# A change to a kernel

A Trainium2 kernel in raw Bass. Each change is traced through the code before it is run; then its result is given, and at the end why.

## The inputs

From the reference program:

~~~python
kernel_name = 'mk_rec_standalone_d1_rec_r8_2362e5'
_drawn_inputs = setup_inputs
def setup_inputs(seed: int=0):
    np.random.seed(seed)
    _w = jnp.asarray
    def _rec_inputs():
        import jax
        import jax.numpy as jnp
        _rk = jax.random.key(seed)
        r_x = 8.71811e-05 + 1.00005 * jax.random.normal(jax.random.fold_in(_rk, 1), (512, 39, 16), jnp.float32)
        return r_x
    r_x = _rec_inputs()
    def _L0_rec_setup():
        import jax, jax.numpy as jnp
        import numpy as np
        B, F, D = (1024, 39, 16)
        HIDDEN = [128, 128, 128]
        def _cin(x, Ws, bs):
            F0 = x.shape[1]
            h = x
            outs = []
            n = len(Ws)
            for i, (W, b) in enumerate(zip(Ws, bs)):
                L = W.shape[-1]
                Fk = h.shape[1]
                Wr = W.reshape(F0, Fk, L)
                z = jnp.einsum('bfd,bgd->bfgd', x, h)
                cur = jax.nn.relu(jnp.einsum('bfgd,fgl->bld', z, Wr) + b[None, :, None])
                if i != n - 1:
                    h = cur[:, :L // 2]
                    direct = cur[:, L // 2:]
                else:
                    direct = cur
                outs.append(direct)
            return jnp.concatenate(outs, axis=1).sum(-1)
        key = jax.random.key(seed)
        ks = jax.random.split(key, 8)
        x = jax.random.normal(ks[0], (B, F, D), dtype=jnp.float32)
        field_nums = [F]
        Ws, bs = ([], [])
        for i, L in enumerate(HIDDEN):
            fan_in = field_nums[0] * field_nums[-1]
            lim = np.sqrt(6.0 / fan_in)
            Ws.append(jax.random.uniform(ks[1 + i], (fan_in, L), jnp.float32, -lim, lim))
            bs.append(jnp.zeros((L,), jnp.float32))
            field_nums.append(L // 2)
        return {'x': x, 'W0': Ws[0], 'W1': Ws[1], 'W2': Ws[2], 'b0': bs[0], 'b1': bs[1], 'b2': bs[2]}
    _L0_rec_all = _L0_rec_setup()
    _L0_rec_in = {k: v for k, v in _L0_rec_all.items() if k in ('W0', 'W1', 'W2', 'b0', 'b1', 'b2')}
    del _L0_rec_all
    return {'r_x': r_x, 'L0_rec_W0': _L0_rec_in['W0'], 'L0_rec_W1': _L0_rec_in['W1'], 'L0_rec_W2': _L0_rec_in['W2'], 'L0_rec_b0': _L0_rec_in['b0'], 'L0_rec_b1': _L0_rec_in['b1'], 'L0_rec_b2': _L0_rec_in['b2']}
def setup_inputs(seed=0):
    import zlib
    import numpy as np
    out = dict(_drawn_inputs(seed))
    spreads = {'L0_rec_b0': (0.0, 0.1), 'L0_rec_b1': (0.0, 0.1), 'L0_rec_b2': (0.0, 0.1)}
    factors = {}
    for name, (base, spread) in spreads.items():
        noise = np.random.default_rng([zlib.crc32(name.encode()), seed]).standard_normal(out[name].shape)
        drawn = base * np.exp(spread * noise) if base else spread * noise
        out[name] = jnp.asarray(drawn.astype(out[name].dtype))
    for name, factor in factors.items():
        out[name] = (out[name] * factor).astype(out[name].dtype)
    return out
~~~

## The kernel

This version passes the check below. Lines that stand in the diff are not repeated here, as marked.

~~~python
from contextlib import ExitStack
import concourse.bass as bass
from concourse import mybir
F32 = mybir.dt.float32
F32R = mybir.dt.float32r
ALU = mybir.AluOpType
ACT = mybir.ActivationFunctionType
P = 128
B = 512
D = 16
F = 39
L = 128
H = L // 2
GROUP = 2
# ... lines 15 to 27 stand in the diff
ORDER = [*range(8), 9, 8]
STEPS = ([(1, g, 0) for g in ORDER] + [(2, g, -1) for g in ORDER[TAIL:]]
         + [(0, g, 1) for g in range(4)] + [(2, g, 0) for g in ORDER[:TAIL]])
# ... lines 31 to 45 stand in the diff
def tally(counts):
    total, at = 0, {}
    for i in range(-1, D + 1):
# ... lines 49 to 55 stand in the diff
        return (i - STEADY) * each + at[STEADY, s]
    return after
groups_over = tally(lambda v, p, n: 1)
vect_over = tally(lambda v, p, n: int(v > 0))
pool_over = tally(lambda v, p, n: int(p > 0))
rounded_over = tally(lambda v, p, n: int(v + p > 0))
# ... lines 62 to 80 stand in the diff
STAGED = WIDE * (B // L)
def stage_at(layer, t):
    if layer < 2:
        return (2 + layer) * TILES[0] + t
    return 4 * STAGED + t if t < GROUP * TAIL else 3 * STAGED + t - GROUP * TAIL
assert stage_at(1, TILES[1]) <= 3 * STAGED >= stage_at(0, 0) + STAGED
W2_ORDER = [*ORDER[TAIL:], *ORDER[:TAIL]]
def pair_rows():
    owner = [p % Q if p < 3 * Q and p % Q < SPARE else None for p in range(P)]
    rest = [f for f in range(SPARE, F) for _ in range(3)]
    rest += range(SPARE, SPARE + sum(f is None for f in owner) - len(rest))
    rest = iter(sorted(rest))
    owner = [next(rest) if f is None else f for f in owner]
    wanted = [6 * owner.count(f) + (f < SPARE) - 1 for f in range(F)]
    has = [{(f + s) % F for s in range(1, F // 2 + 1)} for f in range(F)]
    for short in range(F):
        while len(has[short]) < wanted[short]:
            came, todo = {short: None}, [short]
            for v in todo:
                for u in range(F):
                    if u not in came and v in has[u]:
                        came[u] = v
                        todo.append(u)
            u = next(u for u in todo if len(has[u]) > wanted[u])
            while came[u] is not None:
                has[u].remove(came[u])
                has[came[u]].add(u)
                u = came[u]
    partner = [{} for _ in range(P)]
    for f in range(F):
        gs = [f, *sorted(has[f])]
        for p in (p for p in range(P) if owner[p] == f):
            for t in range(6):
                partner[p][t] = gs.pop()
        if f < SPARE:
            g = gs.pop()
            for k in range(3):
                partner[f + k * Q][6] = g
        assert not gs
    return owner, partner
def cin_kernel(nc, x3_rows, xr_rows, x_rows, w0a, w0b, w1, w1n, w2, w2n, b, ident_dram, out):
    with ExitStack() as ctx:
        def sb(name, shape, dt):
            return ctx.enter_context(nc.sbuf_tensor(name, shape, dt))
        def pb(name, shape):
            return ctx.enter_context(nc.psum_tensor(name, shape, F32))
        def sem(name):
            return ctx.enter_context(nc.semaphore(name))
        xb = [sb(f"xb{k}", [P, TILES[1], B], F32) for k in range(2)]
        xr = sb("xr", [P, TILES[0], B], F32)
        x3 = sb("x3", [P, B], F32)
# ... lines 132 to 138 stand in the diff
        direct01 = sb("direct01", [P, B], F32)
        direct2 = sb("direct2", [P, B], F32)
        sum01 = sb("sum01", [P, B], F32)
        sum2 = sb("sum2", [P, B], F32)
        bias = sb("bias", [P, 3], F32)
        less = sb("less", [P, 3], F32)
        ident = sb("ident", [P, P], F32)
        acc = {n: pb(f"acc{n}", [P, B]) for n in (0, 1, 2)}
        h = {1: pb("h_in1", [P, B]), 2: pb("h_in2", [P, B]), 0: pb("x3p", [P, B])}
# ... lines 148 to 160 stand in the diff
        vect_split, pool_split = sem("vect_split"), sem("pool_split")
        group_used = sem("group_used")
        h_ready = {1: sem("h1_ready"), 2: sem("h2_ready")}
        acc_read = {n: sem(f"acc{n}_read") for n in (0, 1, 2)}
        added01, added2 = sem("added01"), sem("added2")
        blank_ready, cleared, less_ready = sem("blank_ready"), sem("cleared"), sem("less_ready")
        turned, out_done = sem("turned"), sem("out_done")
        out_ready = [sem(f"out_ready{k}") for k in range(3)]
        turned2 = [acc[2], h[2]]
        out_rows = xr[:, 0:2, :].rearrange("p a (k c) -> p (a k) c", c=2 * L)
        half_rows = B // P // 2
        block = ctx.enter_context(nc.Block())
        @block.sync
        def _(sp):
            wide = XLOAD * GROUP
# ... lines 176 to 184 stand in the diff
                first, last = (i == 0, i == D - 2) if isinstance(i, int) else (False, False)
# ... lines 186 to 200 stand in the diff
                    elif g < TAIL:
                        sp.wait_ge(z_made, groups_over(i - 1, STEP[2, g]))
# ... lines 203 to 212 stand in the diff
            def load_native(layer, w_native):
                at, n = NATIVE[layer, NATIVE_OF[layer][0]], len(NATIVE_OF[layer])
# ... lines 215 to 225 stand in the diff
                load_x(0, 0, q)
            load_weights(1, w1, *W1_HALVES[1], w1_in[1])
            load_x(0, 0, 2)
            sp.wait_ge(x3_ready, 1)
# ... lines 230 to 238 stand in the diff
                load_weights(2, w2, t0, t1, w2_in)
            load_native(1, w1n)
            load_native(2, w2n)
            sp.dma_start(ident[:], ident_dram).then_inc(ident_in, 16)
            iteration(0, 0)
            with sp.Fori(0, (D - 4) // 2) as pair:
                iteration(2 * pair + 1, 1)
                iteration(2 * pair + 2, 0)
            iteration(D - 3, 1)
            iteration(D - 2, 0)
            rows = out.rearrange("(k p) c -> p k c", p=P)
            sp.wait_ge(out_ready[0], 1)
            sp.dma_start(rows[:, :, 0:L], out_rows[:, :, 0:L]).then_inc(out_done, 16)
            for n in range(2):
                k0, k1 = half_rows * n, half_rows * (n + 1)
                sp.wait_ge(out_ready[n + 1], 1)
                sp.dma_start(rows[:, k0:k1, L:2 * L], out_rows[:, k0:k1, L:2 * L]).then_inc(out_done, 16)
            sp.wait_ge(out_done, 48)
        @block.vector
        def _(dve):
            def make(i, s, par):
                layer, g, off = STEPS[s]
# ... lines 261 to 271 stand in the diff
                    nth = (i + off) // 2 if isinstance(i, int) else (i + off - (par + off) % 2) // 2
# ... lines 273 to 299 stand in the diff
                for s in steps_of(i):
# ... lines 301 to 306 stand in the diff
            dve.memset(sum01[:], 0.0).then_inc(cleared, 1)
            dve.memset(sum2[:], 0.0).then_inc(cleared, 1)
            folded, first = stage_at(0, 0), STEP[0, 0]
            make(-1, first, 1)
            dve.wait_ge(w0_in, 32)
            for t0, t1 in ((0, GROUP), (GROUP, TILES[0])):
                dve.tensor_tensor(stage[:, folded + t0:folded + t1, :], stage[:, t0:t1, :],
                                  stage[:, TILES[0] + t0:TILES[0] + t1, :], ALU.add).then_inc(w0_folded, 1)
            for s in range(first + 1, first + 4):
                make(-1, s, 1)
            iteration(0, 0)
            with dve.Fori(0, (D - 4) // 2) as pair:
                iteration(2 * pair + 1, 1)
                iteration(2 * pair + 2, 0)
            iteration(D - 3, 1)
            iteration(D - 2, 0)
            iteration(D - 1, 1)
            iteration(D, 0)
            dve.wait_ge(group_used, groups_over(D - 1, A_LAST))
            dve.wait_ge(added01, D)
            dve.scalar_tensor_tensor(sum01[H:L, :], acc[1][H:L, :], less[H:L, 1:2], sum01[H:L, :],
                                     ALU.max, ALU.add).then_inc(added01, 1)
            dve.wait_ge(group_used, groups_over(D - 1, B_LAST))
            dve.wait_ge(added2, D - 1)
            dve.scalar_tensor_tensor(sum2[:], acc[2][:], less[:, 2:3], sum2[:], ALU.max, ALU.add).then_inc(added2, 1)
            dve.wait_ge(added2, D)
            dve.wait_ge(group_used, groups_over(D, B_LAST))
            for n in range(2):
                cols = slice(B // 2 * n, B // 2 * (n + 1))
                dve.scalar_tensor_tensor(sum2[:, cols], acc[0][:, cols], less[:, 2:3], sum2[:, cols],
                                         ALU.max, ALU.add).then_inc(added2, 1)
            dve.wait_ge(turned, 2)
            dve.tensor_copy(out_rows[:, 0:half_rows, L:2 * L],
                            turned2[0][:, 0:B // 2].rearrange("p (k c) -> p k c", c=L)).then_inc(out_ready[1], 1)
        @block.scalar
        def _(act):
            def round_weights(layer, groups):
                for g in groups:
                    v, p, _ = MIX[layer][g]
                    if v + p:
                        at = SPLIT[layer, GROUP * g]
                        s0 = stage_at(layer, GROUP * g)
                        act.activation(wh[:, at:at + v + p, :], stage[:, s0:s0 + v + p, :], ACT.Copy).then_inc(w_rounded, 1)
            def round_products(i, s):
                v, p, _ = mix(i, s)
                rw, slot, k = P, slot_of(i, s), v + p
                if k == 0:
                    return
                if not (isinstance(i, int) and groups_over(i, s) <= RING):
                    act.wait_ge(group_used, groups_over(i, s) - RING)
# ... lines 357 to 362 stand in the diff
                    act.wait_ge(added01, i + 1)
                if h_free is not None:
                    act.wait_ge(z_made, h_free)
                for half in range(2):
                    act.activation(h[layer + 1][half * H:(half + 1) * H, :], acc[layer][0:H, :], ACT.Relu,
                                   bias=bias[0:H, layer:layer + 1]).then_inc(h_ready[layer + 1], 1)
                if layer == 1 and isinstance(i, int) and i == D - 1:
                    return
                act.activation(direct, acc[layer][H:L, :], ACT.Relu,
                               bias=bias[H:L, layer:layer + 1]).then_inc(acc_read[layer], 1)
            def relu_last(i):
                act.wait_ge(group_used, groups_over(i, B_LAST))
                act.wait_ge(added2, i)
                act.activation(direct2[:], acc[2][:], ACT.Relu, bias=bias[:, 2:3]).then_inc(acc_read[2], 1)
            def copy_x3(i, g_done):
                act.wait_ge(x3_in, 16 * (i + 3))
# ... lines 379 to 385 stand in the diff
                        relu_out(1, i, None if number and i < 1 else groups_over(i, B_LAST),
                                 groups_over(i, A_LAST), direct01[H:L, :])
                    if s == B_LAST + LAG[2] and not (number and (i < 1 or i == D - 1)):
                        relu_last(i)
# ... lines 390 to 395 stand in the diff
                        act.wait_ge(w2_in, 16 * len(W2_HALVES))
                        round_weights(2, W2_ORDER)
# ... lines 398 to 407 stand in the diff
                act.activation(h[1][half * H:(half + 1) * H, :], acc[0][0:H, :], ACT.Relu,
                               bias=bias[0:H, 0:1]).then_inc(h_ready[1], 1)
            act.wait_ge(cleared, 1)
            act.activation(sum01[0:H, :], acc[0][H:L, :], ACT.Relu, bias=bias[H:L, 0:1]).then_inc(acc_read[0], 1)
            copy_x3(-1, groups_over(-1, C_LAST))
# ... lines 413 to 426 stand in the diff
            act.wait_ge(turned, 3)
            act.activation(out_rows[:, half_rows:2 * half_rows, L:2 * L],
# ... lines 429 to 443 stand in the diff
                    if r0:
                        if parts:
                            pool.wait_ge(w_split[layer], parts)
                        pool.tensor_tensor(wh[r0:r1, k, :], stage[r0:r1, s0 + t, :], wh[r0:r1, k, :].bitcast(F32),
# ... lines 448 to 458 stand in the diff
                rw, slot = P, slot_of(i, s)
                if p == 0:
                    return
                pool.wait_ge(zh_ready, rounded_over(i, s))
# ... lines 463 to 468 stand in the diff
                pool.tensor_tensor(sum2[:], sum2[:], direct2[:], ALU.add).then_inc(added2, 1)
            def add_first(i):
                pool.wait_ge(acc_read[1], i + 1)
# ... lines 472 to 488 stand in the diff
            pool.wait_ge(less_ready, 1)
# ... lines 490 to 503 stand in the diff
        def _(pe):
            def group(i, s):
                layer, g, off = STEPS[s]
                v, p, _ = mix(i, s)
                slot, n = slot_of(i, s), tiles_of(layer, g)
                number = isinstance(i, int)
                into = acc[0] if layer == 2 and number and i + off == D - 1 else acc[layer]
                first, last = g == 0, s in (A_LAST, B_LAST, C_LAST)
                if first:
                    before_it = i + 1 if layer == 0 else i
                    if into is not acc[layer]:
                        pe.wait_ge(acc_read[0], D)
                    elif not (number and before_it < 1):
                        pe.wait_ge(acc_read[layer], before_it)
                if from_stage(i, s):
                    if layer == 0:
                        pe.wait_ge(w0_folded, 1 if g == 0 else 2)
                    elif layer == 1:
# ... lines 522 to 530 stand in the diff
                        pe.wait_ge(z_made, groups_over(i, s))
                    elif k == 0 and v:
                        pe.wait_ge(vect_split, vect_over(i, s))
                    elif k == 0:
                        pe.wait_ge(pool_split, pool_over(i, s))
                    t = GROUP * g + k
                    d = P
                    if from_stage(i, s):
                        d = Q if (layer, t) == (0, 6) else H if layer and t == HALF else P
                        terms = [(stage[0:d, stage_at(layer, t), :], z[0:d, slot, k, :])]
                    elif k >= v + p:
                        terms = [(wn[0:d, NATIVE[layer, t], :], z[0:d, slot, k, :])]
                    else:
                        at = SPLIT[layer, t]
                        hi, lo = zh[0:d, zh_at(slot) + k, :], zl[0:d, slot, k, :]
                        if (layer, t) == (0, 6):
                            terms = [(wh[:, at, :], zh[:, zh_at(slot) + k, :])]
                        elif layer and t == HALF:
                            terms = [(wh[:, at, :], hi), (wh[:, at, :], lo)]
                        else:
                            terms = [(wh[0:d, at, :], hi), (wl[0:d, at, :], hi), (wh[0:d, at, :], lo)]
                    for m, (w, zz) in enumerate(terms):
# ... lines 553 to 579 stand in the diff
                mm = pe.transpose(acc[1][:, k * L:(k + 1) * L], sum01[:, k * P:(k + 1) * P], ident[:])
            mm.then_inc(turned, 1)
            for n in range(2):
                pe.wait_ge(added2, D + 1 + n)
                for k in range(half_rows):
                    at = (half_rows * n + k) * P
                    mm = pe.transpose(turned2[n][:, k * L:(k + 1) * L], sum2[:, at:at + P], ident[:])
                mm.then_inc(turned, 1)
def kernel(**inputs):
    import numpy as np
    import concourse.bacc as bacc
    from concourse.bass_utils import run_bass_kernel_spmd
    xd = np.ascontiguousarray(inputs["r_x"]).transpose(2, 1, 0)
    xr_rows = np.zeros((D, P, TILES[0], B), xd.dtype)
    x3_rows = np.zeros((D, P, B), xd.dtype)
    owner, partner = pair_rows()
    for p in range(P):
        x3_rows[:, p] = xd[:, owner[p]]
        for t, g in partner[p].items():
            xr_rows[:, p, t] = xd[:, g]
    wide = XLOAD * GROUP
    x_rows = np.stack([xd[:, 0:F:2], xd[:, [*range(1, F, 2), F - 1]]], axis=1)
    x_rows = x_rows.reshape(D, 2, TILES[1] // wide, wide, B).transpose(0, 2, 1, 3, 4)
    x_rows = np.repeat(x_rows, H, axis=2)
    w0 = np.ascontiguousarray(inputs["L0_rec_W0"])
    w0a = np.zeros((P, TILES[0], L), w0.dtype)
    w0b = np.zeros((P, TILES[0], L), w0.dtype)
    for p in range(P):
        for t, g in partner[p].items():
            w0a[p, t] = w0[owner[p] * F + g]
            if g != owner[p]:
                w0b[p, t] = w0[g * F + owner[p]]
    wt = {}
    for n in (1, 2):
        w = np.ascontiguousarray(inputs[f"L0_rec_W{n}"])
        w = np.concatenate([w, w[(F - 1) * H:]]).reshape(TILES[n], P, L).transpose(1, 0, 2)
        wt[f"w{n}"], wt[f"w{n}n"] = w, w[:, NATIVE_OF[n]]
    arrays = {"x3_rows": x3_rows, "xr_rows": xr_rows, "x_rows": x_rows, "w0a": w0a, "w0b": w0b, **wt,
# ... lines 618 to 624 stand in the diff
    cin_kernel(nc, *args)
    return run_bass_kernel_spmd(nc, [arrays], core_ids=[0]).results[0]["out"]
~~~

## The check

Each version is built for the chip and then run in the instruction-level simulator with its race detector on. The run must end, and the outputs must be finite and agree with the reference within bounds. A version can fail by a data race, a semaphore race, a deadlock, NaN or inf, wrong values, a read of memory that it has not written, or a refusal by the build. The simulator fills memory that was never written with NaN and refuses most reads of bytes that still belong to an earlier tile. The race detector takes semaphore waits and drains, with what follows from them, as order. Queue order serves between TensorE's matmuls and transposes, except in the row-tile case below; on another engine it does not order a compute instruction's write after an earlier compute instruction's read, whatever the distance. It also counts as data races, when nothing orders them, two engines on one PSUM bank and 32-partition quadrant, reads included; two matmuls from different row tiles of one tiling mode into one bank and quadrant; and two Pool instructions in which different Q7 cores both read or both write the same 16 partitions, the cores being counted from each operand's start partition. A wait on an engine's compute instruction covers its earlier compute instructions. Most reads of SBUF or PSUM bytes last written under another tensor's name are refused, padding included.

## Change 1, to the kernel above

~~~diff
--- before.py
+++ after.py
@@ -15,13 +15,13 @@
 XLOAD = 2
 SPARE = F * (F + 1) // 2 - 6 * P
 TILES = {0: 7, 1: 20, 2: 20}
-RING = 8
-LAG = {0: 5, 1: 7, 2: 7}
+RING = 7
+LAG = {0: 5, 1: 9, 2: 7}
 Q = P // 4
-VV, PP, PN, V1 = (2, 0, 0), (0, 2, 0), (0, 1, 1), (1, 0, 0)
-PS = PP
-MIX = {0: [VV, PN, PP, V1],
-       1: [VV, PN, PP, PN, VV, PN, PP, PN, PN, PS],
+VV, PP, PN, VN, V1 = (2, 0, 0), (0, 2, 0), (0, 1, 1), (1, 0, 1), (1, 0, 0)
+PS, EARLY = PP, None
+MIX = {0: [EARLY, EARLY, EARLY, V1],
+       1: [VV, PN, PP, PN, VV, PN, PP, PN, PP, PS],
        2: [PP, PN, VV, PN, PP, PN, VV, PN, PN, PS]}
 HALF = F // 2
 TAIL = 6
@@ -31,15 +31,31 @@
 STEP = {(layer, g): s for s, (layer, g, _) in enumerate(STEPS)}
 A_LAST, B_LAST, C_LAST = STEP[1, ORDER[-1]], STEP[2, ORDER[-1]], STEP[0, 3]
 STEADY = 1
-assert len(STEPS) % RING == 0
+EARLY_GROUPS = 3
+EARLY_TILES = EARLY_GROUPS * GROUP
+IN_RING = [s for s, (layer, g, _) in enumerate(STEPS) if MIX[layer][g] is not EARLY]
+assert len(IN_RING) % RING == 0
+MADE_AFTER = {19: 0, 1: 1, 10: 2}
+ADDED_AFTER = {21: 0, 2: 1, 11: 2}
+USED_AT = {4: 0, 12: 1, 17: 2}
+def early_of(i, k, made):
+    return EARLY_GROUPS * (i if made and k == 0 else i - 1) + k
+def early_buffer(par, k, made):
+    return par if (k == 1 or (made and k == 0)) else 1 - par
+def early_count(i, par, k):
+    return (early_of(i, k, False) - early_buffer(par, k, False)) // 2 + 1
+def early_due(i, k, made):
+    if not isinstance(i, int):
+        return True
+    return 0 <= i <= D - 3 if made and k == 0 else 1 <= i <= D - 2
 def steps_of(i):
     if not isinstance(i, int):
-        return list(range(len(STEPS)))
-    return [s for s, (_, _, off) in enumerate(STEPS) if 0 <= i + off < D]
+        return IN_RING
+    return [s for s, (_, _, off) in enumerate(STEPS) if 0 <= i + off < D and (i < 1 or s in IN_RING)]
 def tiles_of(layer, g):
     return min(GROUP, TILES[layer] - GROUP * g)
 def from_stage(i, s):
-    return isinstance(i, int) and (i < 0 or (i == 0 and STEPS[s][0] > 0))
+    return isinstance(i, int) and i < 1
 def mix(i, s):
     layer, g, _ = STEPS[s]
     return (0, 0, tiles_of(layer, g)) if from_stage(i, s) else MIX[layer][g]
@@ -49,7 +65,7 @@
         for s in steps_of(i):
             total += counts(*mix(i, s))
             at[i, s] = total
-    each = sum(counts(*MIX[layer][g]) for layer, g, _ in STEPS)
+    each = sum(counts(*MIX[STEPS[s][0]][STEPS[s][1]]) for s in IN_RING)
     def after(i, s):
         if isinstance(i, int):
             return at[i, s]
@@ -62,19 +78,19 @@
 def slot_of(i, s):
     return (groups_over(i if isinstance(i, int) else STEADY, s) - 1) % RING
 def zh_at(slot):
-    return slot // 2 * 3 + slot % 2 * 2
+    return GROUP * slot
 SPLIT, NATIVE = {}, {}
 for _layer in (0, 1, 2):
-    for _t in range(TILES[_layer]):
+    for _t in range(EARLY_TILES if _layer == 0 else 0, TILES[_layer]):
         _v, _p, _n = MIX[_layer][_t // GROUP]
         assert _v + _p + _n == tiles_of(_layer, _t // GROUP)
-        assert _v + _p <= 2 - STEP[_layer, _t // GROUP] % 2
         _to = SPLIT if _t % GROUP < _v + _p else NATIVE
         _to[_layer, _t] = len(_to)
 NATIVE_OF = {layer: [t for ly, t in NATIVE if ly == layer] for layer in MIX}
-SPLIT_GROUPS = {layer: sum(v + p > 0 for v, p, _ in MIX[layer]) for layer in MIX}
+SPLIT_GROUPS = {layer: sum(v + p > 0 for v, p, _ in MIX[layer]) for layer in (1, 2)}
+W0_ROUNDED = 2
 W2_TAIL_PARTS = TILES[2] // GROUP - TAIL + 1
-W_PARTS = {layer: SPLIT_GROUPS[layer] + (layer > 0) for layer in MIX}
+W_PARTS = {0: 2, 1: SPLIT_GROUPS[1] + 1, 2: SPLIT_GROUPS[2] + 1}
 WIDE = XLOAD * GROUP
 W1_HALVES = [(0, 2 * WIDE), (2 * WIDE, TILES[1])]
 W2_HALVES = [(0, GROUP * TAIL), (GROUP * TAIL, TILES[2])]
@@ -132,7 +148,11 @@
         with nc.sbuf_tensor("z", [P, RING, GROUP, B], F32) as z:
             pass
         zl = sb("zl", [P, RING, GROUP, B], F32R)
-        zh = sb("zh", [P, RING // 2 * 3, B], F32R)
+        zh = sb("zh", [P, RING * GROUP, B], F32R)
+        zh_early = sb("zh_early", [P, 2, GROUP, B], F32R)
+        zl_early = sb("zl_early", [P, 2, GROUP, B], F32R)
+        wh_early = sb("wh_early", [P, EARLY_TILES, L], F32R)
+        wl_early = sb("wl_early", [P, EARLY_TILES, L], F32R)
         wh = sb("wh", [P, len(SPLIT), L], F32R)
         wl = sb("wl", [P, len(SPLIT), L], F32R)
         wn = sb("wn", [P, len(NATIVE), L], F32)
@@ -148,13 +168,14 @@
         zv = pb("zv", [P, 2, B])
         stage = xb[1][:].rearrange("p t (a l) -> p (t a) l", l=L)
         x_in = [[sem(f"x_in{k}_{g}") for g in range(5)] for k in range(2)]
-        xr_in = [sem(f"xr_in{g}") for g in range(2)]
-        xr_first = sem("xr_first")
+        xr_in = [sem(f"xr_in{k}") for k in range(EARLY_GROUPS)]
         x3_in = sem("x3_in")
         x3_ready = sem("x3_ready")
         w0_in, w1_in, w2_in, wn_in = sem("w0_in"), [sem(f"w1_in{k}") for k in range(2)], sem("w2_in"), sem("wn_in")
         bias_in, ident_in = sem("bias_in"), sem("ident_in")
-        w0_folded, w0_native = sem("w0_folded"), sem("w0_native")
+        w0_folded = sem("w0_folded")
+        early_made, early_rounded, early_used = sem("early_made"), sem("early_rounded"), sem("early_used")
+        early_in = [sem(f"early_in{k}") for k in range(2)]
         w_rounded, w_split = sem("w_rounded"), {n: sem(f"w{n}_split") for n in (0, 1, 2)}
         z_made = sem("z_made")
         zh_ready = sem("zh_ready")
@@ -176,9 +197,11 @@
             x_loads = TILES[1] // wide
             def load_x(chunk, par, q):
                 sp.dma_start(xb[par][:, wide * q:wide * (q + 1), :], x_rows[chunk, q, :, :, :]).then_inc(x_in[par][q], 16)
-            def load_shifted(chunk, q):
-                t0, t1 = wide * q, min(wide * (q + 1), TILES[0])
-                sp.dma_start(xr[:, t0:t1, :], xr_rows[chunk, :, t0:t1, :]).then_inc(xr_in[q], 16)
+            def load_shifted(chunk, k):
+                t0, t1 = GROUP * k, GROUP * (k + 1) if k < EARLY_GROUPS - 1 else TILES[0]
+                sp.dma_start(xr[:, t0:t1, :], xr_rows[chunk, :, t0:t1, :]).then_inc(xr_in[k], 16)
+            def early_landed(i, k, par):
+                sp.wait_ge(early_in[early_buffer(par, k, False)], 16 * early_count(i, par, k))
             def load_x3(chunk):
                 sp.dma_start(x3[:], x3_rows[chunk, :, :]).then_inc(x3_in, 16)
             def iteration(i, par):
@@ -186,15 +209,19 @@
                 if not (first or last):
                     sp.wait_ge(x3_ready, i + 2)
                     load_x3(i + 2)
+                if first:
+                    for k in range(EARLY_GROUPS):
+                        sp.wait_ge(z_made, groups_over(0, STEP[0, k] if k < EARLY_GROUPS - 1 else C_LAST))
+                        load_shifted(2, k)
                 for q in range(x_loads):
+                    if q == 3 and not (first or last):
+                        early_landed(i, 0, par)
+                        load_shifted(i + 2, 0)
                     g = max(XLOAD * q, XLOAD * q + 1, key=ORDER.index)
-                    if first and q == 0:
-                        sp.wait_ge(w0_native, sum(ly == 0 for ly, _ in NATIVE))
+                    if first and q < 3:
                         sp.wait_ge(w_split[0], W_PARTS[0])
-                        sp.wait_ge(group_used, groups_over(-1, C_LAST))
-                    elif first and q < 3:
                         sp.wait_ge(w_split[1], W_PARTS[1])
-                        sp.wait_ge(group_used, groups_over(0, A_LAST))
+                        sp.wait_ge(group_used, groups_over(0, C_LAST if q < 2 else A_LAST))
                     elif first:
                         sp.wait_ge(w_split[2], W_PARTS[2] if q > 3 else W2_TAIL_PARTS)
                         sp.wait_ge(group_used, groups_over(0, STEP[2, TAIL - 1] if q > 3 else A_LAST))
@@ -203,10 +230,12 @@
                     else:
                         sp.wait_ge(z_made, groups_over(i, STEP[2, g]))
                     load_x(i + 1, 1 - par, q)
-                if not last:
-                    for q in range(2):
-                        sp.wait_ge(z_made, groups_over(i, STEP[0, XLOAD * q + 1]))
-                        load_shifted(i + 2, q)
+                if not (first or last):
+                    early_landed(i, 1, par)
+                    load_shifted(i + 2, 1)
+                    early_landed(i, 2, par)
+                    sp.wait_ge(z_made, groups_over(i, C_LAST))
+                    load_shifted(i + 2, 2)
             def load_weights(layer, w, t0, t1, landed):
                 at = stage_at(layer, t0)
                 sp.dma_start(stage[:, at:at + t1 - t0, :], w[:, t0:t1, :]).then_inc(landed, 16)
@@ -215,11 +244,11 @@
                 assert [NATIVE[layer, t] for t in NATIVE_OF[layer]] == list(range(at, at + n))
                 sp.dma_start(wn[:, at:at + n, :], w_native).then_inc(wn_in, 16)
             load_x3(0)
-            sp.dma_start(xr[:, 0:GROUP, :], xr_rows[0, :, 0:GROUP, :]).then_inc(xr_first, 16)
+            load_shifted(0, 0)
             sp.dma_start(stage[:, 0:TILES[0], :], w0a).then_inc(w0_in, 16)
             sp.dma_start(stage[:, TILES[0]:2 * TILES[0], :], w0b).then_inc(w0_in, 16)
-            sp.dma_start(xr[:, GROUP:wide, :], xr_rows[0, :, GROUP:wide, :]).then_inc(xr_in[0], 16)
             load_shifted(0, 1)
+            load_shifted(0, 2)
             sp.dma_start(bias[:], b).then_inc(bias_in, 16)
             load_weights(1, w1, *W1_HALVES[0], w1_in[0])
             for q in range(2):
@@ -230,9 +259,9 @@
             load_x3(1)
             for q in range(3, x_loads):
                 load_x(0, 0, q)
-            for q in range(2):
-                sp.wait_ge(z_made, groups_over(-1, STEP[0, XLOAD * q + 1]))
-                load_shifted(1, q)
+            for k in range(EARLY_GROUPS):
+                sp.wait_ge(z_made, groups_over(-1, STEP[0, k] if k < EARLY_GROUPS - 1 else C_LAST))
+                load_shifted(1, k)
             sp.wait_ge(x3_ready, 2)
             load_x3(2)
             for t0, t1 in W2_HALVES:
@@ -261,11 +290,8 @@
                 v, _, _ = mix(i, s)
                 rw, n, slot = P, tiles_of(layer, g), slot_of(i, s)
                 over = groups_over(i, s)
-                if layer == 0 and isinstance(i, int) and i < 0 and g == 0:
-                    dve.wait_ge(xr_first, 16)
-                    dve.wait_ge(x3_ready, 1)
-                elif layer == 0:
-                    dve.wait_ge(xr_in[g // XLOAD], 16 * (i + 2))
+                if layer == 0:
+                    dve.wait_ge(xr_in[min(g, EARLY_GROUPS - 1)], 16 * (i + 2))
                     if g == 0:
                         dve.wait_ge(x3_ready, i + 2)
                 else:
@@ -273,27 +299,37 @@
                     dve.wait_ge(x_in[(par + off) % 2][g // XLOAD], 16 * (nth + 1))
                     if g == 0:
                         dve.wait_ge(h_ready[layer], 2 * (i + 1))
+                t0 = GROUP * g
+                xs = xr if layer == 0 else xb[(par + off) % 2]
                 if v:
                     if not (isinstance(i, int) and vect_over(i, s) == 1):
                         dve.wait_ge(vect_split, vect_over(i, s) - 1)
-                    to = zv[0:rw, 0:n, :]
-                else:
+                    made = dve.tensor_tensor(zv[0:rw, 0:v, :], xs[0:rw, t0:t0 + v, :],
+                                             h[layer][0:rw, :].unsqueeze(1).to_broadcast([rw, v, B]), ALU.mult)
+                if v < n:
                     if not (isinstance(i, int) and over <= RING):
                         dve.wait_ge(group_used, over - RING)
-                    to = z[0:rw, slot, 0:n, :]
-                t0 = GROUP * g
-                xs = xr if layer == 0 else xb[(par + off) % 2]
-                dve.tensor_tensor(to, xs[0:rw, t0:t0 + n, :], h[layer][0:rw, :].unsqueeze(1).to_broadcast([rw, n, B]),
-                                  ALU.mult).then_inc(z_made, 1)
+                    made = dve.tensor_tensor(z[0:rw, slot, v:n, :], xs[0:rw, t0 + v:t0 + n, :],
+                                             h[layer][0:rw, :].unsqueeze(1).to_broadcast([rw, n - v, B]), ALU.mult)
+                made.then_inc(z_made, 1)
+            def make_early(i, k):
+                d = i + 2 if k == 0 else i + 1
+                pair = xr[:, GROUP * k:GROUP * (k + 1), :]
+                dve.wait_ge(xr_in[k], 16 * (d + 1))
+                if k == 0:
+                    dve.wait_ge(x3_ready, d + 1)
+                dve.tensor_tensor(pair, pair, h[0][:].unsqueeze(1).to_broadcast([P, GROUP, B]),
+                                  ALU.mult).then_inc(early_made, 1)
             def split(i, s):
                 rw, slot = P, slot_of(i, s)
+                v = mix(i, s)[0]
                 dve.wait_ge(zh_ready, rounded_over(i, s))
                 if s == C_LAST:
                     dve.tensor_tensor(zh[Q:2 * Q, zh_at(slot), :], zv[Q:2 * Q, 0, :],
                                       zh[Q:2 * Q, zh_at(slot), :].bitcast(F32), ALU.subtract).then_inc(vect_split, 1)
                     return
-                dve.tensor_tensor(zl[0:rw, slot, :, :], zv[0:rw, :, :],
-                                  zh[0:rw, zh_at(slot):zh_at(slot) + 2, :].bitcast(F32),
+                dve.tensor_tensor(zl[0:rw, slot, 0:v, :], zv[0:rw, 0:v, :],
+                                  zh[0:rw, zh_at(slot):zh_at(slot) + v, :].bitcast(F32),
                                   ALU.subtract).then_inc(vect_split, 1)
             def iteration(i, par):
                 waiting = None
@@ -301,6 +337,8 @@
                     make(i, s, par)
                     if waiting is not None:
                         split(i, waiting)
+                    if s in MADE_AFTER and early_due(i, MADE_AFTER[s], True):
+                        make_early(i, MADE_AFTER[s])
                     waiting = s if mix(i, s)[0] else None
                 if waiting is not None:
                     split(i, waiting)
@@ -357,6 +395,14 @@
                 act.wait_ge(z_made, groups_over(i, s))
                 src = zv[0:rw, 0:k, :] if v else z[0:rw, slot, 0:k, :]
                 act.activation(zh[0:rw, zh_at(slot):zh_at(slot) + k, :], src, ACT.Copy).then_inc(zh_ready, 1)
+            def round_early(i, k, par):
+                n, at = early_of(i, k, True), early_buffer(par, k, True)
+                pair = xr[:, GROUP * k:GROUP * (k + 1), :]
+                if not (isinstance(n, int) and n < 2):
+                    act.wait_ge(early_used, n - 1)
+                act.wait_ge(early_made, n + 1)
+                act.activation(zl_early[:, at, :, :], pair, ACT.Copy, scale=-1.0).then_inc(early_rounded, 1)
+                act.activation(zh_early[:, at, :, :], pair, ACT.Copy).then_inc(early_rounded, 1)
             def relu_out(layer, i, h_free, group, direct):
                 act.wait_ge(group_used, group)
                 if layer == 1:
@@ -379,7 +425,7 @@
                 if g_done is not None:
                     act.wait_ge(z_made, g_done)
                 act.activation(h[0][:], x3[:], ACT.Copy).then_inc(x3_ready, 1)
-            def iteration(i):
+            def iteration(i, par):
                 number = isinstance(i, int)
                 for s in steps_of(i):
                     if s == (STEP[2, 0] if number and i in (0, D - 1) else A_LAST + LAG[1]):
@@ -390,6 +436,8 @@
                     if s == C_LAST + LAG[0] and not (number and i > D - 2):
                         relu_out(0, i, groups_over(i, A_LAST), groups_over(i, C_LAST), direct01[0:H, :])
                     round_products(i, s)
+                    if s in MADE_AFTER and early_due(i, MADE_AFTER[s], True):
+                        round_early(i, MADE_AFTER[s], par)
                     if s == C_LAST and not (number and i >= D - 2):
                         copy_x3(i, groups_over(i, C_LAST))
                     if number and i == 0 and s == STEP[2, 0]:
@@ -398,10 +446,9 @@
             act.wait_ge(x3_in, 16)
             act.activation(h[0][:], x3[:], ACT.Copy).then_inc(x3_ready, 1)
             act.wait_ge(w0_folded, 2)
-            round_weights(0, range(4))
-            for layer, t in NATIVE:
-                if layer == 0:
-                    act.activation(wn[:, NATIVE[0, t], :], stage[:, stage_at(0, t), :], ACT.Copy).then_inc(w0_native, 1)
+            whole = stage[:, stage_at(0, 0):stage_at(0, EARLY_TILES), :]
+            act.activation(wh_early[:], whole, ACT.Copy).then_inc(w_rounded, 1)
+            round_weights(0, (3,))
             act.wait_ge(bias_in, 16)
             act.wait_ge(group_used, groups_over(-1, C_LAST))
             for half in range(2):
@@ -413,14 +460,14 @@
             for k, (t0, t1) in enumerate(W1_HALVES):
                 act.wait_ge(w1_in[k], 16)
                 round_weights(1, [g for g in ORDER if t0 <= GROUP * g < t1])
-            iteration(0)
+            iteration(0, 0)
             with act.Fori(0, (D - 4) // 2) as pair:
-                iteration(2 * pair + 1)
-                iteration(2 * pair + 2)
-            iteration(D - 3)
-            iteration(D - 2)
-            iteration(D - 1)
-            iteration(D)
+                iteration(2 * pair + 1, 1)
+                iteration(2 * pair + 2, 0)
+            iteration(D - 3, 1)
+            iteration(D - 2, 0)
+            iteration(D - 1, 1)
+            iteration(D, 0)
             act.wait_ge(turned, 1)
             act.activation(out_rows[:, :, 0:L], acc[1][:].rearrange("p (k c) -> p k c", c=L),
                            ACT.Copy).then_inc(out_ready[0], 1)
@@ -429,15 +476,22 @@
                            turned2[1][:, 0:B // 2].rearrange("p (k c) -> p k c", c=L), ACT.Copy).then_inc(out_ready[2], 1)
         @block.gpsimd
         def _(pool):
+            def split_early_weights():
+                pool.wait_ge(w_rounded, W0_ROUNDED)
+                at, t = SPLIT[0, EARLY_TILES], stage_at(0, EARLY_TILES)
+                pool.tensor_tensor(wl_early[:], stage[:, stage_at(0, 0):t, :], wh_early[:].bitcast(F32),
+                                   ALU.subtract).then_inc(w_split[0], 1)
+                pool.wait_ge(w_split[0], 1)
+                pool.tensor_tensor(wh[2 * Q:3 * Q, at, :], stage[2 * Q:3 * Q, t, :], wh[2 * Q:3 * Q, at, :].bitcast(F32),
+                                   ALU.subtract).then_inc(w_split[0], 1)
+                pool.wait_ge(w_split[0], 2)
             def split_weights(layer, groups, rounded):
                 parts = 0
                 for n, g in enumerate(groups):
                     pool.wait_ge(w_rounded, rounded + n + 1)
                     s0, at = stage_at(layer, GROUP * g), SPLIT[layer, GROUP * g]
                     v, p, _ = MIX[layer][g]
-                    if (layer, g) == (0, 3):
-                        r0, r1, t, k = 2 * Q, 3 * Q, 0, at
-                    elif layer and g == HALF // GROUP:
+                    if g == HALF // GROUP:
                         r0, r1, t, k = H, P, 1, SPLIT[layer, HALF]
                     else:
                         r0, r1, t, k = 0, 0, 0, 0
@@ -448,11 +502,10 @@
                                            ALU.subtract).then_inc(w_split[layer], 1)
                         parts += 1
                         pool.wait_ge(w_split[layer], parts)
-                    many = {(0, 3): 0, (1, HALF // GROUP): 1, (2, HALF // GROUP): 1}.get((layer, g), v + p)
-                    if many:
-                        pool.tensor_tensor(wl[:, at:at + many, :], stage[:, s0:s0 + many, :],
-                                           wh[:, at:at + many, :].bitcast(F32), ALU.subtract).then_inc(w_split[layer], 1)
-                        parts += 1
+                    many = 1 if g == HALF // GROUP else v + p
+                    pool.tensor_tensor(wl[:, at:at + many, :], stage[:, s0:s0 + many, :],
+                                       wh[:, at:at + many, :].bitcast(F32), ALU.subtract).then_inc(w_split[layer], 1)
+                    parts += 1
                 assert parts == W_PARTS[layer]
             def split_products(i, s):
                 _, p, _ = mix(i, s)
@@ -463,6 +516,10 @@
                 hi = zh[0:rw, zh_at(slot):zh_at(slot) + p, :]
                 pool.tensor_tensor(zl[0:rw, slot, 0:p, :], z[0:rw, slot, 0:p, :], hi.bitcast(F32),
                                    ALU.subtract).then_inc(pool_split, 1)
+            def add_early(i, k, par):
+                at = early_buffer(par, k, True)
+                pool.dma_start(zl_early[:, at, :, :].bitcast(F32), xr[:, GROUP * k:GROUP * (k + 1), :],
+                               accum_op=ALU.add).then_inc(early_in[at], 16)
             def add_last(i):
                 pool.wait_ge(acc_read[2], i)
                 pool.wait_ge(added2, i)
@@ -472,17 +529,22 @@
                 pool.wait_ge(acc_read[0], i + 2)
                 pool.wait_ge(added01, i + 1)
                 pool.tensor_tensor(sum01[:], sum01[:], direct01[:], ALU.add).then_inc(added01, 1)
-            def iteration(i):
+            def iteration(i, par):
                 number = isinstance(i, int)
                 for s in steps_of(i):
+                    due = s in ADDED_AFTER and early_due(i, ADDED_AFTER[s], True)
+                    if due:
+                        pool.wait_ge(early_rounded, 2 * early_of(i, ADDED_AFTER[s], True) + 1)
                     split_products(i, s)
+                    if due:
+                        add_early(i, ADDED_AFTER[s], par)
                     if s == 1 and not (number and i < 1):
                         add_first(i - 1)
                     if s == B_LAST + LAG[2] + 1 and not (number and (i < 1 or i == D - 1)):
                         add_last(i)
             pool.memset(direct2[:], 0.0).then_inc(blank_ready, 1)
-            split_weights(0, range(4), 0)
-            split_weights(1, [g for t0, t1 in W1_HALVES for g in ORDER if t0 <= GROUP * g < t1], SPLIT_GROUPS[0])
+            split_early_weights()
+            split_weights(1, [g for t0, t1 in W1_HALVES for g in ORDER if t0 <= GROUP * g < t1], W0_ROUNDED)
             pool.wait_ge(bias_in, 16)
             pool.wait_ge(cleared, 2)
             pool.tensor_scalar(less[:], bias[:], -1.0, None, ALU.mult).then_inc(less_ready, 1)
@@ -490,14 +552,14 @@
             pool.tensor_scalar(sum01[H:L, :], sum01[H:L, :], bias[H:L, 1:2], None, ALU.add).then_inc(added01, 1)
             pool.wait_ge(added01, 1)
             pool.tensor_scalar(sum2[:], sum2[:], bias[:, 2:3], bias[:, 2:3], ALU.add, ALU.add).then_inc(added2, 1)
-            iteration(0)
-            split_weights(2, W2_ORDER, SPLIT_GROUPS[0] + SPLIT_GROUPS[1])
+            iteration(0, 0)
+            split_weights(2, W2_ORDER, W0_ROUNDED + SPLIT_GROUPS[1])
             with pool.Fori(0, (D - 4) // 2) as pair:
-                iteration(2 * pair + 1)
-                iteration(2 * pair + 2)
-            iteration(D - 3)
-            iteration(D - 2)
-            iteration(D - 1)
+                iteration(2 * pair + 1, 1)
+                iteration(2 * pair + 2, 0)
+            iteration(D - 3, 1)
+            iteration(D - 2, 0)
+            iteration(D - 1, 1)
             for s in steps_of(D):
                 split_products(D, s)
         @block.tensor
@@ -522,9 +584,6 @@
                         pe.wait_ge(w1_in[GROUP * g >= W1_HALVES[1][0]], 16)
                     else:
                         pe.wait_ge(w2_in, 16 * len(W2_HALVES))
-                elif number and i == 0 and layer == 0:
-                    pe.wait_ge(w_split[0], W_PARTS[0])
-                    pe.wait_ge(w0_native, sum(ly == 0 for ly, _ in NATIVE))
                 order = [*range(v + p, n), *range(v + p)]
                 for k in order:
                     if k == v + p:
@@ -553,27 +612,43 @@
                         mm = pe.matmul(into[:], w, zz, start=first and k == order[0] and m == 0,
                                        stop=last and k == order[-1] and m == len(terms) - 1)
                 mm.then_inc(group_used, 1)
-            def iteration(i):
+            def early_group(i, k, par):
+                at = early_buffer(par, k, False)
+                if k == 0:
+                    pe.wait_ge(acc_read[0], i + 1)
+                pe.wait_ge(early_rounded, 2 * early_of(i, k, False) + 2)
+                pe.wait_ge(early_in[at], 16 * early_count(i, par, k))
+                for m in range(GROUP):
+                    t, hi = GROUP * k + m, zh_early[:, at, m, :]
+                    pe.matmul(acc[0][:], wh_early[:, t, :], hi, start=t == 0, stop=False)
+                    pe.matmul(acc[0][:], wl_early[:, t, :], hi, start=False, stop=False)
+                    mm = pe.matmul(acc[0][:], wh_early[:, t, :], zl_early[:, at, m, :], start=False, stop=False)
+                mm.then_inc(early_used, 1)
+            def iteration(i, par):
                 for s in steps_of(i):
+                    if s == C_LAST and early_due(i, USED_AT[s], False):
+                        early_group(i, USED_AT[s], par)
                     group(i, s)
+                    if s in USED_AT and s != C_LAST and early_due(i, USED_AT[s], False):
+                        early_group(i, USED_AT[s], par)
             def stay_busy(count):
                 for _ in range(count):
                     pe.matmul(acc[2][:], direct2[:, 0:L], direct2[:], start=True, stop=True)
             pe.wait_ge(blank_ready, 1)
             stay_busy(5)
-            iteration(-1)
+            iteration(-1, 1)
             stay_busy(3)
-            iteration(0)
-            pe.wait_ge(w_split[1], W_PARTS[1])
-            pe.wait_ge(w_split[2], W_PARTS[2])
+            iteration(0, 0)
+            for layer in W_PARTS:
+                pe.wait_ge(w_split[layer], W_PARTS[layer])
             pe.wait_ge(wn_in, 16 * 2)
             with pe.Fori(0, (D - 4) // 2) as pair:
-                iteration(2 * pair + 1)
-                iteration(2 * pair + 2)
-            iteration(D - 3)
-            iteration(D - 2)
-            iteration(D - 1)
-            iteration(D)
+                iteration(2 * pair + 1, 1)
+                iteration(2 * pair + 2, 0)
+            iteration(D - 3, 1)
+            iteration(D - 2, 0)
+            iteration(D - 1, 1)
+            iteration(D, 0)
             pe.wait_ge(ident_in, 16)
             pe.wait_ge(added01, D + 1)
             for k in range(B // P):
@@ -618,7 +693,7 @@
               "b": np.stack([inputs[f"L0_rec_b{n}"] for n in range(3)], axis=1),
               "ident": np.eye(P, dtype=np.float32)}
     arrays = {f"in_{k}": np.ascontiguousarray(v) for k, v in arrays.items()}
-    nc = bacc.Bacc("TRN2", target_bir_lowering=False, num_devices=1)
+    nc = bacc.Bacc("TRN2", target_bir_lowering=False, num_devices=1, dynamic_dma_scratch_size=1024)
     args = [nc.dram_tensor(k, v.shape, mybir.dt.from_np(v.dtype), kind="ExternalInput").ap()
             for k, v in arrays.items()]
     args.append(nc.dram_tensor("out", (B, 2 * L), F32, kind="ExternalOutput").ap())
~~~

### Trace

1. Hunks in order.
- Constants: RING 8→7, LAG[1] 7→9, MIX[0] has three EARLY entries, (1,8) becomes PP.
- Step helpers: IN_RING, MADE_AFTER, ADDED_AFTER, USED_AT, `early_*`, `steps_of`; `from_stage` becomes `i < 1`.
- Tally `each`, `zh_at`, SPLIT/NATIVE, W_PARTS.
- Buffers zh_early, zl_early, wh_early, wl_early; zh resized.
- Semaphores xr_in (three), early_made, early_rounded, early_used, early_in; xr_first and w0_native dropped.
- SP: loads of xr by pair, new waits.
- Vector: `make` writes only needed parts; `make_early` works in place in xr. Scalar: `round_early`. Pool: accumulating DMA `add_early`, `split_early_weights`. PE: `early_group` into acc[0].
- Bacc: scratch size 1024.

2. Step numbers. Layer 1 is s=0..9, layer 2 tail (6,7,9,8) is 10..13, layer 0 is 14..17, layer 2 head is 18..23. A_LAST=9, B_LAST=13, C_LAST=17. IN_RING drops 14, 15, 16, leaving 21, and 21 % 7 = 0. Iteration -1 gives groups 1..4, iteration 0 gives 5..24, iteration 1 gives 25..45. Since 24 % 7 = 45 % 7 = 3, slots repeat every trip. The LAG triggers are 18, 20 and 22, with Pool's at 21; all are in IN_RING. Closed.

3. Early numbering. Made: i=0,k=0 gives n=0; i=1 gives k=1→1, k=2→2, k=0→3. Buffers by formula: 0; then par=1: k=1→1, k=2→0, k=0→1. That is n % 2. Uses at i=1: k=0→0, k=1→1, k=2→2, buffers 0,1,0. `early_count` for n=0 is 1 and for n=2 is 2. The last: k=0 made at i=13 (chunk 15), k=1,2 at i=14; used at i=14. Closed.

4. Does h[0] hold the right chunk? `copy_x3(i, groups_over(i, C_LAST))` writes chunk i+2 after Vector's s=17. k=0 for chunk i+2 is made at s=19 after `x3_ready >= i+3`; k=1 and k=2 follow at s=1 and 10 of the next trip, before the next C_LAST. Closed.

5. acc[0]. `early_group` k=0 waits `acc_read[0], i + 1`; relu_out(0, i-1) brings it to i+1. Start is set only at t==0, stop on (0,3) at s=17. No engine reads that bank until Scalar's s=22 waits for C_LAST. The final layer 2 chunk enters acc[0] after `acc_read[0], D`. Closed.

6. Reuse of zl_early and zh_early. Scalar waits `early_used, n - 1`, so use n-2 is finished, and PE had waited for that buffer's early_in. The Trainium skill says a shared DMA semaphore can be filled by a later DMA; here n-2 has landed before n is issued, so each early_in has one in flight. Deadlock: k=2 at s=10 needs the PE use after s=4; k=0 at s=19 needs the use after s=12; both precede. Closed.

7. Space: xb 80, xr 14, x3 2, zl 28 (z shares its place), zh 28, zh_early and zl_early 16, wh_early and wl_early 6 KiB. SPLIT is 1+16+15=32 tiles, so wh and wl are 16 each; wn has 9 tiles, 4.5. Direct and sum buffers 8, ident 0.5. The sum is 219 KiB, 224256 bytes plus 24 for bias and less. With 1024 bytes of scratch, 229376-1024=228352 remain; about 4 KiB is free, if lines 132-138 add nothing unlisted. The scratch argument's exact effect is not printed.

8. Weight staging. Folded w0 is at 14..20, w1 at 21..40. SP's q=0,1 overwrite 0..31 after `group_used(0, C_LAST)`, w_split[0] >= 2 and w_split[1]; q=2 overwrites 32..47 after A_LAST. Each Pool split follows w_rounded, which covers Scalar's reads. Closed.

9. Operand legality. The in-place product has one PSUM input. The accumulating DMA is issued from Pool, where the Trainium skill places accumulate, and is SBUF to SBUF with F32 on both sides. zl is -round(x) + x, the wanted low part. Whether a float32r matmul operand may be finished by a DMA through a bitcast, the Trainium skill does not say.

10. Who orders the reads of xr before the next load? Readers of a pair: activation zl (early_rounded 2n+1), activation zh (2n+2), and the DMA. Pool waits only `2 * early_of(...) + 1`, which covers zl. Directly before `load_shifted` in iterations after 0, SP waits only `early_in` for k=0 and k=1; for k=2 it also waits `z_made`. Is zh covered some other way?
- k=1: before issuing, Pool runs `split_products(i, 2)`, PP, which waits zh_ready for s=2. Scalar does that after the s=1 rounding, zh included. Covered.
- k=2: `split_products(i, 11)`, (2,7)=PN with p=1, waits zh_ready for s=11, later than Scalar's s=10 work. Covered.
- k=0, i>=1: `split_products(i, 21)`, (2,3)=PN, waits zh_ready for s=21, after s=19. Covered.
- k=0, i=0: `from_stage(0, 21)` is true, so mix is (0,0,2), p==0, and split_products returns without waiting. The DMA for n=0 is issued after early_rounded >= 1 alone.

11. Following n=0 to its overwriter. At i=1, SP at q==3 runs `early_landed(1, 0, 1)`, early_in[0] >= 16, then `load_shifted(3, 0)`, which writes xr[:, 0:2, :]. Other SP waits before that:
- `x3_ready, 3`: copy_x3(0), at Scalar's s=17, before s=19.
- q=0,1,2: z_made up to group (0,23)=24. Vector in iteration 0 has no splits, as every v is 0; its group_used waits reach 17, and PE's groups there wait on z_made and weight loads. h_ready[2] comes at Scalar's s=18.
- In iteration 0: group_used 24 (no Scalar work at or past s=19), and w_split[2] full. That follows w_rounded from `round_weights(2, W2_ORDER)`, run at `s == STEP[2, 0]`=18, again before s=19; Pool's own iteration 0 adds only early_rounded >= 1.
So no wait carries the completion of `act.activation(zh_early[:, at, :, :], pair, ACT.Copy)` for n=0 to SP. Its read of xr pair 0 and the load of chunk 3 are unordered. In time the activation probably ends during the DMA, but that is no semaphore order.

12. Other xr accesses: the in-place multiply waits xr_in[k] at 16*(d+1), which the loads match. The output overlay on xr comes after `turned`, behind the last early use. Closed.

13. Weighing. Values, counts, slots and deadlock paths close. Legality of the DMA-finished float32r operand stays open. The standing fault is the unordered read of xr by the first zh_early activation against SP's load_shifted(3, 0), present on every schedule for a detector that goes by waits. The forecast is a data race at the start of the steady loop.

Verdict before the run: it fails with a data race (chance of passing: 32 in 100).

### Result

The version failed with a data race.

~~~text
RaceCondition: Single-core race (core 0)
WRITE(xr) without proper synchronization with prior op READ(xr) which is Activation instruction #33, but this WRITE is only synchronized with Activation instructions through #32. The current op is SDMA packets on HWDGE queue of SP (qSPDynamicHW) engines 0,1,2,3,4,5,6,7,8,9,10,11,12,13,14,15 (#36 on engine 0).
Prior Instruction I-1032 : ACT Activation out=[dt.float32r@zh_early_set:[[2048, 128], [1, 1024]]] in=[dt.float32@xr_set:[[3584, 128], [1, 1024]], 0, 1, 0] func=ActivationFunctionType.Copy  update:S[early_rounded]++1
Current Instruction I-163 :  SP DMACopy out=[dt.float32@xr_set:[[3584, 128], [1, 1024]], R64[SP_bcreg0_lo:SP_bcreg0_hi]] in=[dt.float32@in_xr_rows_set:R[SP_tmp_161][[3584, 128], [1, 1024]], R64[SP_bcreg0_lo:SP_bcreg0_hi]] queue=qSPDynamicHW mode=Copy oob_is_err=True cce_op=AluOpType.bypass single_packet=False ant_dge_precooked=True  update:S[xr_in0]+=16
~~~

## Trying a fix

Steps 10 and 11 found this. Activation #33, "I-1032", is the first `zh_early` rounding; the write with `xr_in0` is `load_shifted(3, 0)`, ordered only through #32, the `zl_early` rounding. Pool must count both increments before `add_early`; that one line serves all three pairs.

~~~diff
--- before.py
+++ after.py
@@ -535,5 +535,5 @@
                     due = s in ADDED_AFTER and early_due(i, ADDED_AFTER[s], True)
                     if due:
-                        pool.wait_ge(early_rounded, 2 * early_of(i, ADDED_AFTER[s], True) + 1)
+                        pool.wait_ge(early_rounded, 2 * early_of(i, ADDED_AFTER[s], True) + 2)
                     split_products(i, s)
                     if due:
~~~

With `+ 2`, the accumulating DMA follows both roundings, so `early_in` carries the `zh_early` read to SP before every reload of `xr`. Scalar issues both roundings together and neither needs that DMA, so no new cycle appears; later DMAs already followed both through `zh_ready`. What remains is a fault beyond the first trip that this one hid, in values or in the final trips; the printed counts close. Chance of passing: 80 in 100.

The patched version passed the check.

The run confirms that waiting for both roundings removes the race and that no second fault shows in the simulator; the patched version was not run on a chip. The patch cures the fault. It gives up the overlap of the first accumulating DMA with the `zh_early` rounding. By the code, a wait for the second rounding in SP's `early_landed` would also do; it was not run. "before every reload" is too wide: the loads of chunks 1 and 2 wait on `z_made`.

## Why change 1 failed

The check asks that a write be ordered, by semaphore waits or drains, after each earlier read of the same bytes by another engine. Before the change Vector's products alone read `xr` ahead of its reloads, and `z_made` gave SP that order.

For a chip it is unclear: an activation of 1024 elements with immediate scale and bias takes about 1.04 µs, starting about when a DMA with roughly 2 µs of fixed cost may start. So the read probably ends first, by timing alone.

The trace in hindsight. Steps 10 and 11 decided it, and their finding holds. Step 11's list of PE's waits in iteration 0 leaves out `w0_folded` and `acc_read[0]`; both are met by work ahead of Scalar's s=19, so they do not carry the read either.

Step 7's condition on lines 132-138 was needless: those lines stand in the diff and add no further buffer. What it left open was the effect of the scratch argument; the race report comes from a run, so the build accepted the layout of 219 KiB.

Step 9 left open the float32r operand finished by a DMA. The patched version keeps the zl copy and `add_early`, so this check accepts that operand; that settles nothing about a chip. Step 11's "probably ends during the DMA" was a timing guess, rightly given no weight.

To carry over. When a DMA's completion is the only signal to a buffer's next loader, check that the DMA's issuer waited, directly or through other waits, for every other reader of the buffer; on one engine a wait on the last compute instruction that reads it covers the earlier compute instructions that do. Check the peeled first trip separately, where helper routines may return early and drop the waits that cover the loop.
